# A change to a kernel

A Trainium2 kernel in raw Bass. Each change is traced through the code before it is run; then its result is given, and at the end why.

## The inputs

From the reference program:

~~~python
kernel_name = 'mk_recurrent_d1_jaxref_r4_871e61'
~~~

The reference program's inputs, by name, type and shape:

~~~text
L0_attn_x: float32 [4, 2048, 256]
L0_attn_Wq: float32 [256, 256]
L0_attn_bq: float32 [256]
L0_attn_lnq_g: float32 [256]
L0_attn_lnq_b: float32 [256]
L0_attn_Wk: float32 [256, 256]
L0_attn_bk: float32 [256]
L0_attn_lnk_g: float32 [256]
L0_attn_lnk_b: float32 [256]
L0_attn_Wv: float32 [256, 256]
L0_attn_bv: float32 [256]
L0_attn_lnv_g: float32 [256]
L0_attn_lnv_b: float32 [256]
L0_attn_Wphi_q: float32 [256, 256]
L0_attn_bphi_q: float32 [256]
L0_attn_Wphi_k: float32 [256, 256]
L0_attn_bphi_k: float32 [256]
L0_attn_lna_g: float32 [256]
L0_attn_lna_b: float32 [256]
L0_attn_W1: float32 [256, 1024]
L0_attn_b1: float32 [1024]
L0_attn_W2: float32 [1024, 256]
L0_attn_b2: float32 [256]
L0_attn_gamma: float32 []
L0_attn_conv_w: float32 [256, 16, 5]
L0_attn_conv_b: float32 [256]
L0_ffn_ln1_weight: float32 [256]
L0_ffn_ln1_bias: float32 [256]
L0_ffn_ln2_weight: float32 [256]
L0_ffn_ln2_bias: float32 [256]
L0_ffn_qkv_weight: float32 [384, 256]
L0_ffn_proj_weight: float32 [256, 256]
L0_ffn_router_weight: float32 [16, 256]
L0_ffn_moe_w1: float32 [16, 512, 256]
L0_ffn_moe_w2: float32 [16, 256, 512]
~~~

## The kernel

This version passes the check below. Parts that the changes do not touch are left out, as marked.

~~~python
from contextlib import ExitStack
import concourse.bass as bass
from concourse import mybir
F32 = mybir.dt.float32
F32R = mybir.dt.float32r
BF16 = mybir.dt.bfloat16
I32 = mybir.dt.int32
U32 = mybir.dt.uint32
ALU = mybir.AluOpType
ACT = mybir.ActivationFunctionType
AX_X = mybir.AxisListType.X
P = 128
S, NB, E = 4, 2048, 256
HALVES = E // P
T = S * NB
TILES = T // P
BT = NB // P
H, D = 16, 16
KVH, REP = 4, 4
QKV = E + 2 * KVH * D
MLP = 1024
NX, FFN = 16, 512
# ... lines 23 to 25 left out
EPS = 1e-5
# ... lines 27 to 29 left out
class Step:
    def __init__(self, half, odd):
        self.half, self.odd, self.n = half, odd, half * 2 + odd
    def back(self, lag):
        turn = self.odd - lag
        return Step(self.half + turn // 2, turn % 2)
def turns(eng, count, lag, body, reach):
    lead = (reach + 1) // 2
    for t in range(2 * lead):
        body(Step(t // 2, t % 2))
    with eng.Fori(lead, count // 2) as half:
        body(Step(half, 0))
        body(Step(half, 1))
    for t in range(count, count + lag):
        body(Step(t // 2, t % 2))
def exists(step, count):
    return not isinstance(step.n, int) or 0 <= step.n < count
def later(step, k):
    return not isinstance(step.n, int) or step.n >= k
def hold(eng, sem, value, passed):
    eng.wait_ge(sem, value)
    if not isinstance(value, int):
        eng.sem_inc(passed, 1)
class Chain:
    def __init__(self, eng, sem, base=0, passed=None):
        self.eng, self.sem, self.base, self.passed, self.done = eng, sem, base, passed, 0
    def __call__(self, ins, held=None):
        ins.then_inc(self.sem, 1)
        self.done += 1
        value = self.base + self.done
        if self.passed or held:
            hold(self.eng, self.sem, value, self.passed or held)
        else:
            self.eng.wait_ge(self.sem, value)
    def also(self, ins):
        ins.then_inc(self.sem, 1)
        self.done += 1
# ... lines 67 to 75 left out
        mm = pe.matmul(dst, lo, mhi, start=False, stop=end)
    return mm
def build(nc, a, out):
    nc.disable_value_cache = True
    ctx = ExitStack()
    with ctx:
        def sb(name, shape, dt=F32, into=ctx):
            return into.enter_context(nc.sbuf_tensor(name, shape, dt))
# ... lines 84 to 91 stand in the diff
        buf_d = nc.dram_tensor("buf_d", (SLOTS, E), F32).ap()
        h2_d = nc.dram_tensor("h2_d", (SLOTS + P, E), F32).ap()
        ident = sb("ident", [P, P])
# ... lines 95 to 100 left out
        neg_half = sb("neg_half", [P, 4])
        ln1w, ln1b = sb("ln1w", [P, HALVES]), sb("ln1b", [P, HALVES])
        ln2w, ln2b = sb("ln2w", [P, HALVES]), sb("ln2b", [P, HALVES])
# ... lines 104 to 119 left out
        front_only = ExitStack()
        tri = sb("tri", [P, P], BF16, into=front_only)
        ones_b = sb("ones_b", [P, P], BF16, into=front_only)
# ... lines 123 to 131 stand in the diff
        zero_row, zero_fill = sem("zero_row"), sem("zero_fill")
        with ExitStack() as own:
# ... lines 134 to 137 left out
            brow_lo = sb("brow_lo", [1, ROWS], F32R, own)
            brow_hi = sb("brow_hi", [1, ROWS], F32R, own)
# ... lines 140 to 146 stand in the diff
                sem("sums_made"), sem("rows_split"), sem("row_two"))
# ... lines 148 to 153 stand in the diff
                def _(pool):
                    pool.memset(wconv[:], 0.0).then_inc(conv_blank, 1)
# ... lines 156 to 163 stand in the diff
                    step(pool.memset(one_col[:], 1.0))
                    step(pool.affine_select(out=ident[:], in_=ident[:], compare_op=ALU.is_equal, fill=0.0,
# ... lines 166 to 194 left out
                @block.sync
# ... lines 196 to 202 stand in the diff
                    load(wphi[:, 0], a["Wphi_q"].rearrange("(j p) n -> p j n", p=P))
                    load(wphi[:, 1], a["Wphi_k"].rearrange("(j p) n -> p j n", p=P))
                    load(w1[:], a["W1"].rearrange("(j p) n -> p j n", p=P))
# ... lines 206 to 214 left out
                    for g in range(H):
                        c = D * (g % 8)
                        sp.dma_start(wconv[c:c + D, g // 8, :, c:c + D], a["conv_t"][g]).then_inc(conv_in, 16)
# ... lines 218 to 226 left out
                def _(act):
                    def load(dst, name):
                        with nc.allow_non_contiguous_dma(reason="vectors down the partitions"):
                            act.dma_start(dst, col(a[name])).then_inc(loaded, 16)
                    for dst, name in ((ln1w[:], "ln1_weight"), (ln1b[:], "ln1_bias"), (ln2w[:], "ln2_weight"),
# ... lines 232 to 234 left out
                                      (b1c[:], "b1")):
# ... lines 236 to 241 stand in the diff
                    act.wait_ge(sums_made, 1)
                    for j in range(HALVES):
                        step(act.activation(w1[:, j], w1[:, j], ACT.Copy, scale=lna[:, 0, j:j + 1]))
# ... lines 245 to 255 stand in the diff
                                      start=j == 0, stop=j == 1)
                    for j in range(HALVES):
                        pe.matmul(bank[3][0:1, 0:E], lnk[:, 1, j:j + 1], wphi[:, 1, j], start=j == 0, stop=j == 1)
                    for n in range(MLP // P):
                        for j in range(HALVES):
# ... lines 261 to 266 stand in the diff
                    dve.wait_ge(loaded, 16 * LOADS)
                    dve.wait_ge(router_in, 16)
                    dve.wait_ge(masks_made, 1)
# ... lines 270 to 275 stand in the diff
                    step(dve.tensor_tensor(phiq_bias[:], bank[2][:, 0:HALVES], bphi[:, 0], ALU.add))
                    step(dve.tensor_tensor(brow[:, ROW_PHIK:ROW_PHIK + E], bank[3][0:1, 0:E], extra[:, 0:E], ALU.add))
                    step(dve.tensor_tensor(b1c[:], bank[4][:, 0:MLP // P], b1c[:], ALU.add))
# ... lines 279 to 287 stand in the diff
                    dve.wait_ge(wa_high, 1)
                    dve.tensor_tensor(wa_s[1][:], wa[:], wa_s[0][:], ALU.subtract).then_inc(wa_high, 1)
                    dve.wait_ge(act_step, 4)
# ... lines 291 to 305 stand in the diff
            score = sb("score", [P, S, H, S], F32, own)
            shifted = sb("shifted", [P, S, H, S], F32, own)
            prob = sb("prob", [P, S, H, S], F32, own)
            top = sb("top", [P, S * H], F32, own)
            total = sb("total", [P, S * H], F32, own)
            attt = sb("attt", [P, HALVES, S * P], F32, own)
            after = [sb(f"after{p}", [P, S, E], F32, own) for p in range(2)]
            stats2 = sb("stats2", [P, S, 6], F32, own)
# ... lines 314 to 320 stand in the diff
            xn1_made = sem("xn1_made")
            xn_turned, xnt_made = sem("xn_turned"), sem("xnt_made")
            qkv_done, qkv_even, qkv_odd = sem("qkv_done"), sem("qkv_even"), sem("qkv_odd")
            mha_step, score_ready, exp_done, prob_made = sem("mha_step"), sem("score_ready"), sem("exp_done"), sem("prob_made")
# ... lines 325 to 335 stand in the diff
            def sums_of(s):
                return bank[6 + s // 2][:, s % 2 * E:(s % 2 + 1) * E]
            with nc.Block() as block:
                @block.sync
                def _(sp):
                    def turn(t):
                        if exists(t, BT):
                            if later(t, 2):
                                sp.wait_ge(xn_made, t.n * S - S)
                            sp.dma_start(x[t.odd][:], rows_of(a["x"], t)).then_inc(x_in[t.odd], 16)
# ... lines 346 to 348 left out
                        if exists(t, BT):
                            sp.wait_ge(after_made, t.n * 2 + 2)
                            sp.dma_start(rows_of(after_d, t), after[t.odd][:]).then_inc(after_out[t.odd], 16)
                            sp.wait_ge(ln2_made, t.n * S + S)
                            sp.dma_start(rows_of(ln2_d, t), ln2[t.odd][:]).then_inc(ln2_out[t.odd], 16)
# ... lines 354 to 356 left out
                    sp.wait_ge(zero_fill, 16 * NX)
                @block.gpsimd
                def _(pool):
                    def inverse_root(out_, var, eps, step, tmp):
# ... lines 361 to 379 stand in the diff
                            hold(pool, a_mv, t.n * S + S, pool_passed)
                            step = Chain(pool, a_norm, t.n * A_NORM, pool_passed)
# ... lines 382 to 458 stand in the diff
                            act.wait_ge(a_mv, t.n * S + S)
                            if later(t, 2):
                                act.wait_ge(after_out[t.odd], t.half * 16)
                            for k in range(2):
                                act.activation(after[t.odd][:, 2 * k:2 * k + 2].rearrange("p s e -> p (s e)"), bank[6 + k][:],
                                               ACT.Copy).then_inc(after_made, 1)
# ... lines 465 to 467 left out
                        t = t0.back(2)
                        if exists(t, BT):
# ... lines 470 to 480 stand in the diff
                        for j in range(HALVES):
                            for s in range(S):
# ... lines 483 to 505 stand in the diff
                            if later(t, 1):
                                pe.wait_ge(attt_made, t.n * 2)
                            pe.wait_ge(weighed_made, t.n * 7 + 7)
                            for j in range(HALVES):
                                for i, (s, u) in enumerate(PAIRS):
                                    part = early[t.odd][:, i] if i < 3 else weighed[:, i - 3]
# ... lines 512 to 517 stand in the diff
                                    mm = pe.matmul(bank[6 + s // 2][:, s % 2 * E:(s % 2 + 1) * E], attt[:, j, s * P:(s + 1) * P],
# ... lines 519 to 559 stand in the diff
                    dve.wait_ge(masked_out, 1)
# ... lines 561 to 568 left out
                    def front_stats(t):
                        dve.wait_ge(x_in[t.odd], t.half * 16 + 16)
                        moments([x[t.odd][:, s] for s in range(S)], stats, mv[t.odd], x_stats, x_mv, t)
                    def residual(t):
                        dve.wait_ge(proj_done, t.n * 2 + 2)
# ... lines 574 to 580 stand in the diff
                        dve.wait_ge(qkv_odd, t.n * 2 + 2)
                        step = Chain(dve, mha_step, t.n * MHA)
                        if later(t, 1):
                            dve.wait_ge(mha_step, t.n * MHA)
                        for i, (s, u) in enumerate(PAIRS):
                            key = q[:, u, E:E + KVH * D].rearrange("p (g d) -> p g d", d=D).unsqueeze(2).to_broadcast((P, KVH, REP, D))
                            mul = dve.tensor_tensor(prod[:, i].rearrange("p (g r d) -> p g r d", r=REP, d=D),
                                                    q[:, s, 0:E].rearrange("p (g r d) -> p g r d", r=REP, d=D), key, ALU.mult)
                        step(mul)
                        return step
                    def scores(t, step):
                        for s in range(S):
                            first = PAIRS.index((s, 0))
                            red = dve.tensor_reduce(score[:, s, :, 0:s + 1].rearrange("p h u -> p u h"),
                                                    prod[:, first:first + s + 1].rearrange("p u (h d) -> p u h d", d=D), AX_X, ALU.add)
                        step(red)
                        step(dve.tensor_reduce(top[:], score[:].rearrange("p s h u -> p (s h) u"), AX_X, ALU.max))
                        dve.tensor_tensor(shifted[:].rearrange("p s h u -> p (s h) u"), score[:].rearrange("p s h u -> p (s h) u"),
                                          top[:].unsqueeze(2).to_broadcast((P, S * H, S)), ALU.subtract).then_inc(score_ready, 1)
                    def weigh(t, step):
                        dve.wait_ge(exp_done, t.n + 1)
                        flat = prob[:].rearrange("p s h u -> p (s h) u")
                        step(dve.tensor_reduce(total[:], flat, AX_X, ALU.add))
                        step(dve.reciprocal(total[:], total[:]))
                        dve.tensor_tensor(flat, flat, total[:].unsqueeze(2).to_broadcast((P, S * H, S)), ALU.mult).then_inc(prob_made, 1)
                        dve.wait_ge(prob_made, t.n + 1)
# ... lines 607 to 613 stand in the diff
                                prob[:, s, :, u].rearrange("p (g r) -> p g r", r=REP).unsqueeze(3).to_broadcast((P, KVH, REP, D)),
# ... lines 615 to 637 stand in the diff
            chosen = sb("chosen", [P, TILES, NX], BF16, own)
            counts = sb("counts", [TILES, NX], F32, own)
            before = sb("before", [TILES, TILES, NX], BF16, own)
# ... lines 641 to 655 left out
            with nc.Block() as block:
# ... lines 657 to 671 left out
                def _(act):
                    act.wait_ge(route_step, SHIFTED)
                    act.activation(odds[:], logit, ACT.Exp).then_inc(odds_made, 1)
                    act.wait_ge(route_step, SECOND + 1)
                    act.activation(second[:], second[:], ACT.Exp).then_inc(second_made, 1)
# ... lines 677 to 737 left out
            sem("conv_done"), sem("c_stats"), sem("c_mv"), sem("c_norm"), sem("an_made"), sem("res_step"))
# ... lines 739 to 745 stand in the diff
        F_CHUNKS = MLP // P
# ... lines 747 to 759 left out
        def attend(first, scatters):
# ... lines 761 to 763 left out
            with ExitStack() as mem:
# ... lines 765 to 847 left out
                with nc.Block() as block:
                    @block.sync
                    def _(sp):
# ... lines 851 to 857 left out
                        def load_tile(job):
                            p = job % 2
                            if job >= 2:
                                sp.wait_ge(scattered[p], 32 * (rounds(job) - 1))
                            sp.dma_start(lt[p][:], tile(ln2_d, job)).then_inc(lt_in[p], 16)
# ... lines 863 to 924 left out
                    def _(pool):
                        pool.memset(vn[:, :, :, P:P + 1].rearrange("p i j c -> p (i j) c"), 1.0).then_inc(vn_ones, 1)
                        def inverse_root(n, mv_, step):
                            width = n[0].shape[-1]
                            step.also(pool.tensor_scalar(n[3], mv_[0], -1.0, None, ALU.mult))
                            step(pool.tensor_scalar(n[2], mv_[1], EPS, None, ALU.add))
                            step(pool.tensor_tensor(n[0], n[2], neg_half[:, 0:width], ALU.pow))
                            step(pool.tensor_tensor(n[1], n[3], n[0], ALU.mult))
# ... lines 933 to 936 left out
                        def scatter(job):
                            p = job % 2
                            pool.wait_ge(lt_in[p], 16 * rounds(job))
                            for k in range(2):
                                pool.indirect_dma_start(buf_d, bass.IndirectOffsetOnAxis(to_row[:, job, k:k + 1], axis=0),
                                                        lt[p][:], None, bounds_check=SLOTS - 1,
                                                        oob_is_err=False).then_inc(scattered[p], 16)
# ... lines 944 to 992 left out
                    def _(act):
                        def silu(job):
                            act.wait_ge(job_mixed, job + 1)
                            act.activation(picked[job % RING][:, 1], picked[job % RING][:, 0], ACT.Tanh, scale=0.5).then_inc(job_silu, 1)
                        def norm_x(b, i):
# ... lines 998 to 1000 left out
                            act.activation(xnb[:, i], xa[g % 2][:, k], ACT.Identity,
                                           bias=xnorm[g % 2][:, 1, k:k + 1], scale=xnorm[g % 2][:, 0, k:k + 1]).then_inc(axn_made, 1)
# ... lines 1003 to 1006 left out
                        def first_loop(b, i):
                            if i < BT:
# ... lines 1009 to 1013 left out
                                act.activation(xtile[i % 2][0].rearrange("p j c -> p (j c)"), bank[X_BANK][:, 0:E], ACT.Copy).then_inc(xt_high, 1)
# ... lines 1015 to 1019 left out
                            if 0 <= k < BT:
# ... lines 1021 to 1026 left out
                                for r in range(3):
# ... lines 1028 to 1032 left out
                                    act.activation(dst, src, ACT.Identity, bias=n[:, 1, r:r + 1],
                                                   scale=n[:, 0, r:r + 1]).then_inc(qkvn_made, 1)
# ... lines 1035 to 1046 left out
                        def phi_q(b, g):
                            act.wait_ge(phiq_done, b * (2 * GROUPS) + 2 * g + 2)
                            for j in range(HALVES):
                                act.activation(tq[:, j, g * GROUP * P:(g + 1) * GROUP * P], bank[PHI_BANKS[g][j]][:], ACT.Tanh,
                                               bias=phiq_bias[:, j:j + 1]).then_inc(tq_made, 1)
# ... lines 1052 to 1621 left out
~~~

## The check

Each version is built for the chip and then run in the instruction-level simulator with its race detector on. The run must end, and the outputs must be finite and agree with the reference within bounds. A version can fail by a data race, a semaphore race, a deadlock, NaN or inf, wrong values, a read of memory that it has not written, or a refusal by the build. The simulator fills memory that was never written with NaN and refuses most reads of bytes that still belong to an earlier tile. The race detector takes semaphore waits and drains, with what follows from them, as order. Queue order serves between TensorE's matmuls and transposes, except in the row-tile case below; on another engine it does not order a compute instruction's write after an earlier compute instruction's read, whatever the distance. It also counts as data races, when nothing orders them, two engines on one PSUM bank and 32-partition quadrant, reads included; two matmuls from different row tiles of one tiling mode into one bank and quadrant; and two Pool instructions in which different Q7 cores both read or both write the same 16 partitions, the cores being counted from each operand's start partition. A wait on an engine's compute instruction covers its earlier compute instructions. Most reads of SBUF or PSUM bytes last written under another tensor's name are refused, padding included.

## Change 1, to the kernel above

~~~diff
--- before.py
+++ after.py
@@ -84,8 +84,7 @@
         def sem(name):
             return ctx.enter_context(nc.semaphore(name))
         bank = [ctx.enter_context(nc.psum_tensor(f"bank{i}", [P, 512], F32)) for i in range(8)]
-        dve_passed, pool_passed, pe_passed, sp_passed, act_passed = (
-            sem("dve_passed"), sem("pool_passed"), sem("pe_passed"), sem("sp_passed"), sem("act_passed"))
+        dve_passed, pool_passed = sem("dve_passed"), sem("pool_passed")
         ln2_d = nc.dram_tensor("ln2_d", (T, E), F32).ap()
         after_d = nc.dram_tensor("after_d", (T, E), F32).ap()
         s_d = nc.dram_tensor("s_d", (T, E), F32).ap()
@@ -123,9 +122,10 @@
         earlier = sb("earlier", [TILES, TILES], BF16, into=front_only)
         rank_e = sb("rank_e", [P, NX], into=front_only)
         one_col = sb("one_col", [P, 1], into=front_only)
-        wqkv = sb("wqkv", [P, HALVES, QKV], into=front_only)
+        wqkv = sb("wqkv", [P, HALVES, QKV + NX], into=front_only)
         wproj = sb("wproj", [P, HALVES, E], into=front_only)
-        wrouter = sb("wrouter", [P, HALVES, P], into=front_only)
+        wrouter = sb("wrouter", [P, HALVES, NX], into=front_only)
+        wproj_router = sb("wproj_router", [P, HALVES, NX], into=front_only)
         router_bias = sb("router_bias", [P, NX], into=front_only)
         logits = sb("logits", [P, S, BT, NX], into=front_only)
         zeros = sb("zeros", [P, CAP // P, E], into=front_only)
@@ -140,7 +140,8 @@
             extra = sb("extra", [1, 4 * E], F32, own)
             gamma = sb("gamma", [P, 1], F32, own)
             ones_f = sb("ones_f", [P, P], F32, own)
-            bcast = sb("bcast", [P, 2, HALVES, P], F32, own)
+            bcast = sb("bcast", [P, 3, HALVES, P], F32, own)
+            wproj_t = sb("wproj_t", [P, HALVES, E], F32, own)
             masks_made, loaded, pool_step = sem("masks_made"), sem("loaded"), sem("pool_step")
             conv_blank, conv_in = sem("conv_blank"), sem("conv_in")
             sums_made, rows_split, row_two = (
@@ -148,6 +149,8 @@
             act_step, w1_split, wa_high = sem("act_step"), sem("w1_split"), sem("wa_high")
             zeroed, phi_zero, router_in = sem("zeroed"), sem("phi_zero"), sem("router_in")
             setup_step, rows_blank = sem("setup_step"), sem("rows_blank")
+            wproj_turned, wproj_t_made, router_middled, wproj_routed = (
+                sem("wproj_turned"), sem("wproj_t_made"), sem("router_middled"), sem("wproj_routed"))
             LOADS = 33
             with nc.Block() as block:
                 @block.gpsimd
@@ -156,8 +159,7 @@
                     pool.memset(brow2[:].bitcast(F32), 0.0).then_inc(rows_blank, 1)
                     pool.memset(zeros[:], 0.0).then_inc(zeroed, 1)
                     step = Chain(pool, pool_step)
-                    step(pool.memset(wrouter[:], 0.0))
-                    pool.dma_start(wrouter[:, :, 0:NX], a["router_t"].rearrange("(j p) n -> p j n", p=P)).then_inc(router_in, 16)
+                    pool.dma_start(wrouter[:], a["router_t"].rearrange("(j p) n -> p j n", p=P)).then_inc(router_in, 16)
                     for t in (ident, diag, headmask, headmask_t, tri, earlier, ones_f, ones_b):
                         step(pool.memset(t[:], 1.0))
                     step(pool.memset(neg_half[:], -0.5))
@@ -196,7 +198,7 @@
                 def _(sp):
                     def load(dst, src):
                         sp.dma_start(dst, src).then_inc(loaded, 16)
-                    load(wqkv[:], a["qkv_t"].rearrange("(j p) n -> p j n", p=P))
+                    load(wqkv[:, :, 0:QKV], a["qkv_t"].rearrange("(j p) n -> p j n", p=P))
                     load(wproj[:], a["proj_t"].rearrange("(j p) n -> p j n", p=P))
                     for i, name in enumerate(("Wq", "Wk", "Wv")):
                         load(wa[:, :, i * E:(i + 1) * E], a[name].rearrange("(j p) n -> p j n", p=P))
@@ -236,6 +238,8 @@
                         load(dst, name)
                     act.wait_ge(loaded, 16 * LOADS)
                     act.activation(phik_zero[:], bphi[:, 1], ACT.Tanh).then_inc(phi_zero, 1)
+                    act.wait_ge(wproj_turned, 1)
+                    act.activation(wproj_t[:].rearrange("p c m -> p (c m)"), bank[5][:], ACT.Copy).then_inc(wproj_t_made, 1)
                     step = Chain(act, act_step)
                     step(act.activation(w2_s[0][:], w2[:], ACT.Copy))
                     act.activation(wa_s[0][:], wa[:], ACT.Copy).then_inc(wa_high, 1)
@@ -245,11 +249,16 @@
                     step(act.activation(w1_s[0][:], w1[:], ACT.Copy))
                 @block.tensor
                 def _(pe):
-                    pe.wait_ge(setup_step, 5)
+                    pe.wait_ge(setup_step, 7)
+                    for c in range(HALVES):
+                        for m in range(HALVES):
+                            mm = pe.transpose(bank[5][:, c * E + m * P:c * E + (m + 1) * P], wproj[:, m, c * P:(c + 1) * P], ident[:])
+                    mm.then_inc(wproj_turned, 1)
                     for j in range(HALVES):
-                        pe.matmul(bank[0][:, 0:QKV], bcast[:, 0, j], wqkv[:, j], start=j == 0, stop=j == 1)
-                    for j in range(HALVES):
-                        pe.matmul(bank[1][:, 0:P], bcast[:, 1, j], wrouter[:, j], start=j == 0, stop=j == 1)
+                        pe.matmul(bank[0][:, 0:QKV], bcast[:, 0, j], wqkv[:, j, 0:QKV], start=j == 0, stop=j == 1)
+                    for k in range(2):
+                        for j in range(HALVES):
+                            pe.matmul(bank[1][:, k * NX:(k + 1) * NX], bcast[:, 1 + k, j], wrouter[:, j], start=j == 0, stop=j == 1)
                     for n in range(HALVES):
                         for j in range(HALVES):
                             pe.matmul(bank[2][:, n:n + 1], wphi[:, 0, j, n * P:(n + 1) * P], lnq[:, 1, j:j + 1],
@@ -261,6 +270,13 @@
                             last = pe.matmul(bank[4][:, n:n + 1], w1[:, j, n * P:(n + 1) * P], lna[:, 1, j:j + 1],
                                              start=j == 0, stop=j == 1)
                     last.then_inc(sums_made, 1)
+                    pe.wait_ge(wproj_t_made, 1)
+                    pe.wait_ge(router_middled, HALVES)
+                    for m in range(HALVES):
+                        for c in range(HALVES):
+                            mm = pe.matmul(bank[6][:, m * NX:(m + 1) * NX], wproj_t[:, c, m * P:(m + 1) * P], wqkv[:, c, QKV:QKV + NX],
+                                           start=c == 0, stop=c == 1)
+                    mm.then_inc(wproj_routed, 1)
                 @block.vector
                 def _(dve):
                     step = Chain(dve, setup_step)
@@ -270,6 +286,7 @@
                     for j in range(HALVES):
                         step(dve.tensor_scalar(bcast[:, 0, j], ones_f[:], ln1b[:, j:j + 1], ln1w[:, j:j + 1], ALU.mult, ALU.subtract))
                         step(dve.tensor_scalar(bcast[:, 1, j], ones_f[:], ln2b[:, j:j + 1], None, ALU.mult))
+                        step(dve.tensor_scalar(bcast[:, 2, j], ones_f[:], ln2w[:, j:j + 1], None, ALU.mult))
                     step(dve.tensor_copy(one_rows[:], ones_f[:]))
                     dve.wait_ge(sums_made, 1)
                     step(dve.tensor_copy(router_bias[:], bank[1][:, 0:NX]))
@@ -279,9 +296,11 @@
                     step(dve.tensor_scalar(brow[:, ROW_CONV:ROW_CONV + E], extra[:, E:2 * E], gamma[0:1, 0:1], None, ALU.mult))
                     step(dve.tensor_tensor(brow[:, ROW_OUT:ROW_OUT + E], extra[:, 2 * E:3 * E], extra[:, 3 * E:4 * E], ALU.add))
                     for j in range(HALVES):
-                        for w, g in ((wqkv, ln1w), (wrouter, ln2w)):
-                            step(dve.tensor_scalar(w[:, j], w[:, j], g[:, j:j + 1], None, ALU.mult))
-                        step(dve.scalar_tensor_tensor(wqkv[:, j], bank[0][:, 0:QKV], 1.0 / E, wqkv[:, j], ALU.mult, ALU.add))
+                        step(dve.tensor_scalar(wrouter[:, j], wrouter[:, j], ln2w[:, j:j + 1], None, ALU.mult))
+                        dve.scalar_tensor_tensor(wqkv[:, j, QKV:QKV + NX], bank[1][:, NX:2 * NX], -1.0 / E, wrouter[:, j],
+                                                 ALU.mult, ALU.add).then_inc(router_middled, 1)
+                        step(dve.tensor_scalar(wqkv[:, j, 0:QKV], wqkv[:, j, 0:QKV], ln1w[:, j:j + 1], None, ALU.mult))
+                        step(dve.scalar_tensor_tensor(wqkv[:, j, 0:QKV], bank[0][:, 0:QKV], 1.0 / E, wqkv[:, j, 0:QKV], ALU.mult, ALU.add))
                     dve.tensor_copy(brow_hi[:], brow[:]).then_inc(rows_split, 1)
                     dve.wait_ge(rows_split, 1)
                     dve.tensor_tensor(brow_lo[:], brow[:], brow_hi[:], ALU.subtract).then_inc(rows_split, 1)
@@ -291,15 +310,17 @@
                     dve.tensor_tensor(w1_s[1][:], w1[:], w1_s[0][:], ALU.subtract).then_inc(w1_split, 1)
                     dve.wait_ge(phi_zero, 1)
                     step(dve.tensor_scalar(phik_zero[:], phik_zero[:], 1.0, None, ALU.add))
+                    dve.wait_ge(wproj_routed, 1)
+                    step(dve.tensor_copy(wproj_router[:].rearrange("p m n -> p (m n)"), bank[6][:, 0:HALVES * NX]))
         with ExitStack() as own:
             x = [sb(f"x{p}", [P, S, E], F32, own) for p in range(2)]
             xn = [sb(f"xn{p}", [P, S, E], F32, own) for p in range(2)]
             stats = sb("stats", [P, S, 6], F32, own)
             mv = [sb(f"mv{p}", [P, S, 2], F32, own) for p in range(2)]
-            norm = [sb(f"norm{p}", [P, 8, S], F32, own) for p in range(2)]
+            norm = [sb(f"norm{p}", [P, 10, S], F32, own) for p in range(2)]
             xn1 = sb("xn_twice", [P, S, E], F32, own)
             xnt = sb("xnt", [P, HALVES, S * P], F32, own)
-            qkv = [sb(f"qkv{p}", [P, S, QKV], F32, own) for p in range(2)]
+            qkv = [sb(f"qkv{p}", [P, S, QKV + NX], F32, own) for p in range(2)]
             prod = sb("prod", [P, 10, E], F32, own)
             weighed = sb("weighed", [P, 7, E], F32, own)
             early = [sb(f"early{p}", [P, 3, E], F32, own) for p in range(2)]
@@ -314,7 +335,9 @@
             mv2 = [sb(f"mv2{p}", [P, S, 2], F32, own) for p in range(2)]
             norm2 = [sb(f"norm2{p}", [P, 4, S], F32, own) for p in range(2)]
             ln2 = [sb(f"ln2{p}", [P, S, E], F32, own) for p in range(2)]
-            ln2t = sb("ln2t", [P, HALVES, S * P], F32, own)
+            own_logit = [sb(f"own_logit{p}", [P, S, NX], F32, own) for p in range(2)]
+            att_logit = sb("att_logit", [P, S, NX], F32, own)
+            both_logit = sb("both_logit", [P, S, NX], F32, own)
             PAIRS = [(s, t) for s in range(S) for t in range(s + 1)]
             x_in = [sem("x_in0"), sem("x_in1")]
             x_stats, x_mv, x_norm, xn_made = sem("x_stats"), sem("x_mv"), sem("x_norm"), sem("xn_made")
@@ -325,11 +348,11 @@
             weighed_made = sem("weighed_made")
             att_turned, attt_made, proj_done, after_made = sem("att_turned"), sem("attt_made"), sem("proj_done"), sem("after_made")
             a_stats, a_mv, a_norm, ln2_made = sem("a_stats"), sem("a_mv"), sem("a_norm"), sem("ln2_made")
-            ln2_turned, ln2t_made, router_done = sem("ln2_turned"), sem("ln2t_made"), sem("router_done")
-            xn_used, logit_made = sem("xn_used"), sem("logit_made")
+            own_logit_made, att_logit_made, router_done = sem("own_logit_made"), sem("att_logit_made"), sem("router_done")
+            xn_used, logit_step = sem("xn_used"), sem("logit_step")
             ln2_out, after_out = [sem("ln2_out0"), sem("ln2_out1")], [sem("after_out0"), sem("after_out1")]
             masked_out = sem("masked_out")
-            X_NORM, A_NORM = 8, 4
+            X_NORM, A_NORM, LOGIT = 10, 4, 2
             MHA = 6
             def rows_of(dram, step):
                 return dram.rearrange("(s b p) e -> p b s e", s=S, p=P)[:, bass.ds(step.n, 1)].rearrange("p b s e -> p (b s) e")
@@ -361,19 +384,46 @@
                         step(pool.tensor_scalar(tmp, var, eps, None, ALU.add))
                         step(pool.tensor_tensor(out_, tmp, neg_half[:, 0:S], ALU.pow))
                     def turn(t0):
+                        t = t0.back(2)
+                        if exists(t, BT):
+                            pool.wait_ge(x_norm, t.n * X_NORM + X_NORM)
+                            pool.wait_ge(qkv_even, t.n * 2 + 2)
+                            if later(t, 2):
+                                pool.wait_ge(logit_step, t.n * LOGIT - LOGIT)
+                            pool.wait_ge(qkv_odd, t.n * 2 + 2)
+                            pool.tensor_tensor(own_logit[t.odd][:], qkv[t.odd][:, :, QKV:QKV + NX],
+                                               norm[t.odd][:, 9].unsqueeze(2).to_broadcast((P, S, NX)), ALU.mult).then_inc(own_logit_made, 1)
                         t = t0
                         if exists(t, BT):
                             mean, var = mv[t.odd][:, :, 0], mv[t.odd][:, :, 1]
                             n = norm[t.odd]
+                            if later(t, 2):
+                                pool.wait_ge(own_logit_made, t.n - 1)
+                                pool.wait_ge(xn_made, t.n * S - S)
                             hold(pool, x_mv, t.n * S + S, pool_passed)
                             step = Chain(pool, x_norm, t.n * X_NORM, pool_passed)
-                            inverse_root(n[:, 0], var, EPS, step, n[:, 3])
-                            step(pool.tensor_tensor(n[:, 4], mean, n[:, 0], ALU.mult))
-                            step(pool.tensor_scalar(n[:, 1], n[:, 4], -1.0, None, ALU.mult))
-                            step(pool.tensor_tensor(n[:, 5], n[:, 0], n[:, 0], ALU.mult))
-                            step(pool.tensor_tensor(n[:, 6], n[:, 5], var, ALU.mult))
-                            inverse_root(n[:, 2], n[:, 6], EPS, step, n[:, 7])
+                            step(pool.tensor_scalar(n[:, 4], var, 1.0 + EPS, EPS * EPS, ALU.mult, ALU.add))
+                            step(pool.tensor_tensor(n[:, 2], n[:, 4], neg_half[:, 0:S], ALU.pow))
+                            step(pool.tensor_scalar(n[:, 5], mean, -1.0, None, ALU.mult))
+                            step(pool.tensor_tensor(n[:, 6], n[:, 5], n[:, 2], ALU.mult))
+                            step(pool.tensor_scalar(n[:, 3], n[:, 6], 1.0, None, ALU.add))
+                            inverse_root(n[:, 0], var, EPS, step, n[:, 7])
+                            step(pool.tensor_tensor(n[:, 1], n[:, 5], n[:, 0], ALU.mult))
+                            step(pool.tensor_tensor(n[:, 8], n[:, 4], n[:, 2], ALU.mult))
+                            step(pool.tensor_tensor(n[:, 9], n[:, 8], n[:, 0], ALU.mult))
                         t = t0.back(2)
+                        if exists(t, BT):
+                            pool.wait_ge(prob_made, t.n + 1)
+                            if later(t, 1):
+                                pool.wait_ge(att_turned, t.n * 2)
+                            for i, (s, u) in enumerate(PAIRS[3:]):
+                                value = qkv[t.odd][:, u, E + KVH * D:QKV].rearrange("p (g d) -> p g d", d=D)
+                                pool.tensor_tensor(
+                                    weighed[:, i].rearrange("p (g r d) -> p g r d", r=REP, d=D),
+                                    value.unsqueeze(2).to_broadcast((P, KVH, REP, D)),
+                                    prob[:, s, :, u].rearrange("p (g r) -> p g r", r=REP).unsqueeze(3).to_broadcast((P, KVH, REP, D)),
+                                    ALU.mult).then_inc(weighed_made, 1)
+                        t = t0.back(3)
                         if exists(t, BT):
                             mean, var = mv2[t.odd][:, :, 0], mv2[t.odd][:, :, 1]
                             n = norm2[t.odd]
@@ -382,77 +432,65 @@
                             inverse_root(n[:, 0], var, EPS, step, n[:, 2])
                             step(pool.tensor_tensor(n[:, 3], mean, n[:, 0], ALU.mult))
                             step(pool.tensor_scalar(n[:, 1], n[:, 3], -1.0, None, ALU.mult))
-                        t = t0.back(1)
-                        if exists(t, BT):
-                            pool.wait_ge(prob_made, t.n + 1)
-                            if later(t, 1):
-                                pool.wait_ge(att_turned, t.n * 2)
-                            for i, (s, u) in enumerate(PAIRS[3:]):
-                                value = qkv[t.odd][:, u, E + KVH * D:].rearrange("p (g d) -> p g d", d=D)
-                                pool.tensor_tensor(
-                                    weighed[:, i].rearrange("p (g r d) -> p g r d", r=REP, d=D),
-                                    value.unsqueeze(2).to_broadcast((P, KVH, REP, D)),
-                                    prob[:, s, :, u].rearrange("p (g r) -> p g r", r=REP).unsqueeze(3).to_broadcast((P, KVH, REP, D)),
-                                    ALU.mult).then_inc(weighed_made, 1)
-                    turns(pool, BT, 2, turn, 4)
+                            hold(pool, att_logit_made, t.n + 1, pool_passed)
+                            hold(pool, own_logit_made, t.n + 1, pool_passed)
+                            step = Chain(pool, logit_step, t.n * LOGIT, pool_passed)
+                            step(pool.tensor_tensor(both_logit[:], own_logit[t.odd][:], att_logit[:], ALU.add))
+                            step(pool.tensor_tensor(logits[:, :, bass.ds(t.n, 1), :].rearrange("p s b n -> p (s b) n"), both_logit[:],
+                                                    n[:, 0].unsqueeze(2).to_broadcast((P, S, NX)), ALU.mult))
+                    turns(pool, BT, 3, turn, 5)
                 @block.scalar
                 def _(act):
                     def keep_qkv(t, s):
                         act.wait_ge(qkv_done, t.n * S + s + 1)
-                        act.activation(qkv[t.odd][:, s], bank[5 - s % 2][:, 0:QKV], ACT.Copy).then_inc(qkv_even, 1)
+                        act.activation(qkv[t.odd][:, s], bank[5 - s % 2][:, 0:QKV + NX], ACT.Copy).then_inc(qkv_even, 1)
                     def turn(t0):
-                        t = t0.back(3)
-                        if exists(t, BT):
-                            act.wait_ge(ln2_turned, t.n + 1)
+                        t = t0
+                        if exists(t, BT):
+                            act.wait_ge(x_norm, t.n * X_NORM + X_NORM)
+                            if later(t, 1):
+                                act.wait_ge(xn_turned, t.n)
+                            for s in range(S):
+                                act.activation(xn1[:, s], x[t.odd][:, s], ACT.Identity,
+                                               bias=norm[t.odd][:, 3, s:s + 1], scale=norm[t.odd][:, 2, s:s + 1]).then_inc(xn1_made, 1)
+                        t = t0.back(2)
+                        if exists(t, BT):
                             if later(t, 1):
                                 act.wait_ge(router_done, t.n)
-                            for j in range(HALVES):
-                                act.activation(ln2t[:, j], bank[j][:], ACT.Copy).then_inc(ln2t_made, 1)
-                        t = t0.back(2)
-                        if exists(t, BT):
-                            if later(t, 1):
-                                act.wait_ge(proj_done, t.n * 2)
                             for j in range(HALVES):
                                 act.wait_ge(att_turned, t.n * 2 + j + 1)
                                 act.activation(attt[:, j], bank[2 + j][:], ACT.Copy).then_inc(attt_made, 1)
                         t = t0
                         if exists(t, BT):
-                            act.wait_ge(x_norm, t.n * X_NORM + 4)
+                            act.wait_ge(xn_turned, t.n + 1)
+                            if later(t, 1):
+                                act.wait_ge(qkv_done, t.n * S)
+                            for j in range(HALVES):
+                                act.activation(xnt[:, j], bank[j][:], ACT.Copy).then_inc(xnt_made, 1)
+                        t = t0.back(1)
+                        if exists(t, BT):
+                            act.wait_ge(score_ready, t.n + 1)
+                            if later(t, 1):
+                                act.wait_ge(weighed_made, t.n * 7)
+                            act.activation(prob[:], shifted[:], ACT.Exp, scale=float(D) ** -0.5).then_inc(exp_done, 1)
+                        t = t0
+                        if exists(t, BT):
                             if later(t, 2):
                                 act.wait_ge(xn_used, t.n - 1)
                             for s in range(S):
                                 act.activation(xn[t.odd][:, s], x[t.odd][:, s], ACT.Identity,
                                                bias=norm[t.odd][:, 1, s:s + 1], scale=norm[t.odd][:, 0, s:s + 1]).then_inc(xn_made, 1)
-                            act.wait_ge(x_norm, t.n * X_NORM + X_NORM)
-                            act.wait_ge(xn_made, t.n * S + S)
+                        t = t0.back(2)
+                        if exists(t, BT):
+                            act.wait_ge(router_done, t.n + 1)
                             if later(t, 1):
-                                act.wait_ge(xn_turned, t.n)
-                            for s in range(S):
-                                act.activation(xn1[:, s], xn[t.odd][:, s], ACT.Identity, bias=one_col[:, 0:1],
-                                               scale=norm[t.odd][:, 2, s:s + 1]).then_inc(xn1_made, 1)
-                        t = t0.back(1)
-                        if exists(t, BT):
-                            act.wait_ge(score_ready, t.n + 1)
-                            if later(t, 1):
-                                act.wait_ge(weighed_made, t.n * 7)
-                            act.activation(prob[:], shifted[:], ACT.Exp, scale=float(D) ** -0.5).then_inc(exp_done, 1)
-                        t = t0
-                        if exists(t, BT):
-                            act.wait_ge(xn_turned, t.n + 1)
-                            if later(t, 1):
-                                act.wait_ge(qkv_done, t.n * S)
-                            for j in range(HALVES):
-                                act.activation(xnt[:, j], bank[j][:], ACT.Copy).then_inc(xnt_made, 1)
-                        t = t0.back(3)
-                        if exists(t, BT):
-                            act.wait_ge(router_done, t.n + 1)
-                            act.activation(logits[:, :, bass.ds(t.n, 1), :].rearrange("p s b n -> p (s b) n"),
-                                           bank[4][:].rearrange("p (s n) -> p s n", s=S)[:, :, 0:NX], ACT.Copy).then_inc(logit_made, 1)
+                                act.wait_ge(logit_step, t.n * LOGIT)
+                            act.activation(att_logit[:].rearrange("p s n -> p (s n)"), bank[4][:, 0:S * NX], ACT.Copy).then_inc(att_logit_made, 1)
                         t = t0
                         if exists(t, BT):
                             if later(t, 2):
                                 act.wait_ge(mha_step, t.n * MHA - MHA)
-                                act.wait_ge(weighed_made, t.n * 7 - 7)
+                                act.wait_ge(own_logit_made, t.n - 1)
                             keep_qkv(t, 0)
                         t = t0.back(2)
                         if exists(t, BT):
@@ -470,11 +508,10 @@
                             act.wait_ge(a_norm, t.n * A_NORM + A_NORM)
                             if later(t, 2):
                                 act.wait_ge(ln2_out[t.odd], t.half * 16)
-                                act.wait_ge(ln2_turned, t.n - 1)
                             for s in range(S):
                                 act.activation(ln2[t.odd][:, s], sums_of(s), ACT.Identity,
                                                bias=norm2[t.odd][:, 1, s:s + 1], scale=norm2[t.odd][:, 0, s:s + 1]).then_inc(ln2_made, 1)
-                    turns(act, BT, 3, turn, 5)
+                    turns(act, BT, 2, turn, 4)
                 @block.tensor
                 def _(pe):
                     def turned(src, banks, done):
@@ -483,23 +520,6 @@
                                 last = pe.transpose(banks[j][:, s * P:(s + 1) * P], src[:, s, j * P:(j + 1) * P], ident[:])
                         last.then_inc(done, 1)
                     def turn(t0):
-                        t = t0.back(2)
-                        if exists(t, BT):
-                            pe.wait_ge(xn_made, t.n * S + S)
-                            if later(t, 1):
-                                pe.wait_ge(ln2_made, t.n * S)
-                            for k in range(2):
-                                mm = pe.matmul(bank[6 + k][:], ident[:], xn[t.odd][:, 2 * k:2 * k + 2].rearrange("p s e -> p (s e)"),
-                                               start=True, stop=False)
-                            mm.then_inc(xn_used, 1)
-                        t = t0.back(3)
-                        if exists(t, BT):
-                            pe.wait_ge(ln2_made, t.n * S + S)
-                            if exists(t.back(-2), BT):
-                                pe.wait_ge(xnt_made, t.back(-2).n * 2 + 2)
-                            else:
-                                pe.wait_ge(xnt_made, BT * 2)
-                            turned(ln2[t.odd], bank[0:2], ln2_turned)
                         t = t0.back(2)
                         if exists(t, BT):
                             pe.wait_ge(mha_step, t.n * MHA + MHA)
@@ -512,6 +532,21 @@
                                     last = pe.matmul(bank[2 + j][:, s * P:(s + 1) * P], part[:, j * P:(j + 1) * P], ident[:],
                                                      start=u == 0, stop=u == s)
                                 last.then_inc(att_turned, 1)
+                            pe.wait_ge(xn_made, t.n * S + S)
+                            if later(t, 1):
+                                pe.wait_ge(ln2_made, t.n * S)
+                            for k in range(2):
+                                mm = pe.matmul(bank[6 + k][:], ident[:], xn[t.odd][:, 2 * k:2 * k + 2].rearrange("p s e -> p (s e)"),
+                                               start=True, stop=False)
+                            mm.then_inc(xn_used, 1)
+                        t = t0
+                        if exists(t, BT):
+                            pe.wait_ge(xn1_made, t.n * S + S)
+                            if later(t, 1):
+                                pe.wait_ge(xnt_made, t.n * 2)
+                            turned(xn1, bank[0:2], xn_turned)
+                        t = t0.back(2)
+                        if exists(t, BT):
                             for j in range(HALVES):
                                 pe.wait_ge(attt_made, t.n * 2 + j + 1)
                                 for s in range(S):
@@ -519,41 +554,28 @@
                                                    wproj[:, j], start=False, stop=s % 2 == 1 and j == 1)
                                     if s % 2 and j:
                                         mm.then_inc(proj_done, 1)
-                        t = t0
-                        if exists(t, BT):
-                            pe.wait_ge(xn1_made, t.n * S + S)
-                            if later(t, 3):
-                                pe.wait_ge(ln2t_made, t.n * 2 - 4)
+                            if exists(t.back(-1), BT):
+                                pe.wait_ge(qkv_odd, t.back(-1).n * 2 + 2)
                             if later(t, 1):
-                                pe.wait_ge(xnt_made, t.n * 2)
-                            turned(xn1, bank[0:2], xn_turned)
-                        t = t0.back(3)
-                        if exists(t, BT):
-                            pe.wait_ge(ln2t_made, t.n * 2 + 2)
-                            if exists(t.back(-2), BT):
-                                pe.wait_ge(qkv_odd, t.back(-2).n * 2 + 2)
-                            else:
-                                pe.wait_ge(qkv_odd, BT * 2)
-                            if later(t, 1):
-                                pe.wait_ge(logit_made, t.n)
+                                pe.wait_ge(att_logit_made, t.n)
                             for s in range(S):
                                 for j in range(HALVES):
-                                    mm = pe.matmul(bank[4][:, s * P:(s + 1) * P], ln2t[:, j, s * P:(s + 1) * P], wrouter[:, j],
+                                    mm = pe.matmul(bank[4][:, s * NX:(s + 1) * NX], attt[:, j, s * P:(s + 1) * P], wproj_router[:, j],
                                                    start=j == 0, stop=j == 1)
                             mm.then_inc(router_done, 1)
                         t = t0
                         if exists(t, BT):
                             pe.wait_ge(xnt_made, t.n * 2 + 2)
                             for s in range(S):
-                                if s == 1 and later(t, 3):
-                                    pe.wait_ge(logit_made, t.n - 2)
+                                if s == 1 and later(t, 2):
+                                    pe.wait_ge(att_logit_made, t.n - 1)
                                 if s >= 2 or later(t, 1):
                                     pe.wait_ge(qkv_odd if s % 2 else qkv_even, t.n * 2 + s // 2)
                                 for j in range(HALVES):
-                                    mm = pe.matmul(bank[5 - s % 2][:, 0:QKV], xnt[:, j, s * P:(s + 1) * P], wqkv[:, j],
+                                    mm = pe.matmul(bank[5 - s % 2][:, 0:QKV + NX], xnt[:, j, s * P:(s + 1) * P], wqkv[:, j],
                                                    start=j == 0, stop=j == 1)
                                 mm.then_inc(qkv_done, 1)
-                    turns(pe, BT, 3, turn, 5)
+                    turns(pe, BT, 2, turn, 4)
                 @block.vector
                 def _(dve):
                     dve.memset(score[:], -1e30).then_inc(masked_out, 1)
@@ -574,7 +596,7 @@
                         moments([sums_of(s) for s in range(S)], stats2, mv2[t.odd], a_stats, a_mv, t)
                     def keep_qkv(t, s):
                         dve.wait_ge(qkv_done, t.n * S + s + 1)
-                        dve.tensor_copy(qkv[t.odd][:, s], bank[5 - s % 2][:, 0:QKV]).then_inc(qkv_odd, 1)
+                        dve.tensor_copy(qkv[t.odd][:, s], bank[5 - s % 2][:, 0:QKV + NX]).then_inc(qkv_odd, 1)
                     def products(t):
                         q = qkv[t.odd]
                         dve.wait_ge(qkv_even, t.n * 2 + 2)
@@ -607,7 +629,7 @@
                         if later(t, 2):
                             dve.wait_ge(att_turned, t.n * 2 - 2)
                         for i, (s, u) in enumerate(PAIRS[:3]):
-                            value = qkv[t.odd][:, u, E + KVH * D:].rearrange("p (g d) -> p g d", d=D)
+                            value = qkv[t.odd][:, u, E + KVH * D:QKV].rearrange("p (g d) -> p g d", d=D)
                             mul = dve.tensor_tensor(
                                 early[t.odd][:, i].rearrange("p (g r d) -> p g r d", r=REP, d=D),
                                 value.unsqueeze(2).to_broadcast((P, KVH, REP, D)),
@@ -615,23 +637,24 @@
                                 ALU.mult)
                         step(mul)
                     def turn(t0):
+                        t = t0.back(2)
+                        if exists(t, BT):
+                            keep_qkv(t, 3)
+                            mha = products(t)
+                            scores(t, mha)
                         if exists(t0, BT):
                             front_stats(t0)
-                        if exists(t0.back(1), BT):
-                            keep_qkv(t0.back(1), 3)
-                        if exists(t0.back(1), BT):
-                            mha = products(t0.back(1))
-                        if exists(t0.back(1), BT):
-                            scores(t0.back(1), mha)
-                        if exists(t0.back(2), BT):
-                            residual(t0.back(2))
-                        if exists(t0.back(1), BT):
-                            weigh(t0.back(1), mha)
+                        if exists(t, BT):
+                            weigh(t, mha)
                             assert mha.done == MHA, mha.done
-                        if exists(t0, BT):
-                            if later(t0, 2):
-                                dve.wait_ge(weighed_made, t0.n * 7 - 7)
-                            keep_qkv(t0, 1)
+                        if exists(t0.back(3), BT):
+                            residual(t0.back(3))
+                        t = t0.back(1)
+                        if exists(t, BT):
+                            if later(t, 2):
+                                dve.wait_ge(weighed_made, t.n * 7 - 7)
+                                dve.wait_ge(own_logit_made, t.n - 1)
+                            keep_qkv(t, 1)
                     turns(dve, BT, 3, turn, 5)
         with ExitStack() as own:
             hot = [sb(f"hot{k}", [P, TILES, NX], F32, own) for k in range(2)]
@@ -739,7 +762,7 @@
         an_turned, ant_made, up_done, gel_made, down_done, s_made = (
             sem("an_turned"), sem("ant_made"), sem("up_done"), sem("gel_made"), sem("down_done"), sem("s_made"))
         s_out = [sem("s_out0"), sem("s_out1")]
-        lt_in, scattered, where_made = [sem("lt_in0"), sem("lt_in1")], [sem("scattered0"), sem("scattered1")], sem("where_made")
+        lt_in, scattered = [sem("lt_in0"), sem("lt_in1")], [sem("scattered0"), sem("scattered1")]
         ant_high, gel_split = sem("ant_high"), sem("gel_split")
         vn_ones = sem("vn_ones")
         ends_zero = sem("ends_zero")
~~~

### Trace

1. Hunks in order.
- Semaphores `pe_passed`, `sp_passed`, `act_passed` go.
- `wqkv` gains NX columns, `wrouter` shrinks to NX, `wproj_router` is new. Setup gets a third `bcast` plane, `wproj_t` and four semaphores.
- Pool setup drops the `wrouter` memset, and the load of `wqkv` is narrowed to 0:QKV.
- ACT copies bank 5 to `wproj_t`.
- PE waits `setup_step` 7, transposes `wproj` into bank 5, makes two sums in bank 1 and a product in bank 6.
- DVE builds router columns in `wqkv` and copies bank 6 out.
- Main block: `norm` has 10 rows, `qkv` is 400 wide, `ln2t` goes, and three logit buffers come.
- Pool, ACT, PE and DVE turns are reordered. DVE attention moves to lag 2 and its residual to lag 3; Pool's second norm moves to lag 3.
- `where_made` goes.

2. Setup counts. DVE makes three steps per j plus `one_rows`: 2*3+1 = 7, the value PE awaits; before it was 2*2+1 = 5. DVE waits `loaded`, `router_in` and `masks_made` before those steps, so `wproj`, `wrouter` and `ident` are covered for the transposes. LOADS is unaffected, since `wrouter` counts on `router_in`.

3. Is `wrouter` or the tail of `wqkv` read unwritten? The DMA fills all [P,2,16] of `wrouter`. `wqkv[:, j, QKV:QKV + NX]` is written by `scalar_tensor_tensor` with `router_middled`, and PE waits for HALVES of it before the bank 6 matmuls. The earlier bank 0 matmuls read only 0:QKV. The later wide reads are in the next block. Closed.

4. Setup cycle? PE transposes, ACT copies (`wproj_turned`), PE reaches `sums_made`, DVE makes `router_middled`, PE makes `wproj_routed`, and DVE copies last. ACT's new wait needs only the first PE group. No cycle. Bank 5 is PE then ACT, bank 6 PE then DVE, each with a wait; DVE reads banks 0 and 1 after `sums_made` while PE is in bank 6.

5. Algebra. The transpose of `wproj[:, m, c*P..]` at column c*256+m*128 gives `wproj_t[n, c, k]`, so bank 6 holds proj_t times Rc. Rc is router*ln2w minus its column mean, so a vector of ones times Rc is 0 and the +1 in `xn1` vanishes. With v = var, n4 = v(1+EPS)+EPS² and n2 = n4^-0.5, which equals the product of both roots. n9 = n4*n2*n0 is the inverse of the second root, turning `xn1`@Rc into `xn`@Rc. n3 = 1 - mean*n2 and n1 = -mean*n0. The sum, times the LN2 root, is the old logit without bias; `router_bias` still comes from bank 1 columns 0:16. The steps count 1,2,3,4,5, then two, then three: 10 = X_NORM, and rows 0 to 9 fit.

6. Operands. A matmul of 400 fp32 columns fits the 512 of one bank, the limit in the Trainium skill's PSUM page. Pool's new operands are all SBUF, so that page's ban on GpSimd in PSUM is kept. The bank 4 router groups are consecutive, each closed before the next `start`, so clearing the bank's bits harms no open sum. `wqkv` grows 128 bytes and `ln2t` frees 4 KiB; setup grows about 3 KiB against a total that is not printed.

7. `qkv` reuse. ACT's `keep_qkv(T,0)` now waits `mha_step` and `own_logit_made`, not `weighed_made`. Can it overwrite values that Pool's `weighed(T-2)` still reads? Pool issues those after `own_logit(T-2)`, so that semaphore is not enough. Earlier in the same ACT turn, however, `attt(T-2)` waits `att_turned`, and PE made that after `weighed_made` at (T-2)*7+7. For T=4: `att_turned` 6, behind `weighed_made` 21. Closed transitively. DVE's own write waits `weighed_made` and `own_logit_made` directly, and its own reads are awaited through `step(mul)`.

8. `norm` reuse at T: Pool waits `own_logit_made` T-1 and `xn_made` (T-1)*S, so both readers of tile T-2 are done; `xn1` precedes `xn` on ACT. `x`: SP's wait on `xn_made` covers the new `xn1` read too. `mv`: `xn` follows the full `x_norm` wait, so the reload of `x` and then DVE are behind Pool's reads.

9. Logit buffers. `own_logit(t)` waits `logit_step` 2t-2, so tile t-2 is consumed. `att_logit(t)` waits 2t, so tile t-1. `both_logit` is reused only after the chain's own wait. Pool's reads of `own_logit` and `att_logit` sit behind the two `hold` calls. Closed.

10. Bank 4 is shared by qkv odd (DVE) and the router (ACT). Router(T-2) waits `qkv_odd` for both of T-1 and `att_logit_made` T-2; qkv(T,1) waits `att_logit_made` T-1. At T=2: `qkv_odd` 4, and then qkv s=1 waits 1. At T=17, `back(-1)` does not exist, but T=16 already waited `qkv_odd` 32. Banks 6 and 7: identity(T-2) waits `ln2(T-3)`, behind the DVE moments. Banks 0 and 1 wait `xnt_made`, banks 2 and 3 `attt_made`.

11. `attt` reuse: ACT waits `router_done` t, which follows the projection on PE, so the dropped `proj_done` wait is covered. `prob`: exp(T-1) waits `weighed_made`, and `score_ready`, which follows DVE's early products. `xn`: `xn_used` T-1 still guards it.

12. Deadlock, middle turn T=8. ACT exp(7) needs DVE turn 9's first part, which needs DVE turn 8's end: weigh(6), residual(5), keep(7,1). Exp(6) was in ACT turn 7; proj(5) and qkv(7) are PE turn 7. PE qkv(7,3) waits keep(7,1), and residual(5) ahead of it needs PE's earlier projection only. ACT turn 7's `after(5)` and `ln2(5)` need DVE turn 8 and Pool turn 8. Pool turn 8 needs x_mv(8), prob(6) and att_logit(5), all earlier. No cycle among the four.

13. First trips. T=0: qkv(0,3) waits `qkv_odd` 1, made in DVE turn 1 after front_stats(1); `x` 1 loads without a wait on `xn`. Last: DVE and Pool run to turn 18 (lag 3), so residual(15) and logits(15) exist; ACT turn 17 waits for residual(15). Symbolic turns start at 6 for lag 3 and 4 for lag 2, where every `later` holds.

14. SP. Does a store block a load? SP's lag stands in left-out lines. With lag 3, turn 8 stores tile 5, ready from DVE turn 8 after front_stats(8), whose `x` was loaded just before: open. With lag 2, storing tile 6 before loading x(9) would wait on residual(6), in DVE turn 9 behind front_stats(9), a cycle. The printed lines do not settle the lag.

15. Forecast. No printed line shows a race, a missing writer or wrong algebra. The riskiest new access is ACT's overwrite of `qkv`, closed by the `att_turned` wait in the same turn. SP's unseen lag is the remaining risk, as a hang. A pass is likeliest.

Verdict before the run: it passes the check (chance of passing: 73 in 100).

### Result

The version passed the check.

## Why change 1 passed

A near version deadlocked:

~~~text
DeadlockException: Deadlock detected!
simulate(): machine quiescent with 46 timeline(s) still parked — deadlock:
  core 0 I-1355: parked on SemWait { wait: SyncWait { sync_type: semaphore, id: 128, ant_name: Some("x_norm"), wait_mode: sem_ge_imm, wait_value: Some(30), wait_reg: None }, receive_overhead_ns: 4 }
  core 0 I-1847: parked on SemWait { wait: SyncWait { sync_type: semaphore, id: 140, ant_name: Some("weighed_made"), wait_mode: sem_ge_imm, wait_value: Some(7), wait_reg: None }, receive_overhead_ns: 29 }
[cut]
~~~

From that version to this one:

~~~diff
--- before.py
+++ after.py
@@ -385,12 +385,21 @@
                         step(pool.tensor_tensor(out_, tmp, neg_half[:, 0:S], ALU.pow))
                     def turn(t0):
+                        t = t0.back(2)
+                        if exists(t, BT):
+                            pool.wait_ge(x_norm, t.n * X_NORM + X_NORM)
+                            pool.wait_ge(qkv_even, t.n * 2 + 2)
+                            if later(t, 2):
+                                pool.wait_ge(logit_step, t.n * LOGIT - LOGIT)
+                            pool.wait_ge(qkv_odd, t.n * 2 + 2)
+                            pool.tensor_tensor(own_logit[t.odd][:], qkv[t.odd][:, :, QKV:QKV + NX],
+                                               norm[t.odd][:, 9].unsqueeze(2).to_broadcast((P, S, NX)), ALU.mult).then_inc(own_logit_made, 1)
                         t = t0
                         if exists(t, BT):
                             mean, var = mv[t.odd][:, :, 0], mv[t.odd][:, :, 1]
                             n = norm[t.odd]
-                            hold(pool, x_mv, t.n * S + S, pool_passed)
                             if later(t, 2):
                                 pool.wait_ge(own_logit_made, t.n - 1)
                                 pool.wait_ge(xn_made, t.n * S - S)
+                            hold(pool, x_mv, t.n * S + S, pool_passed)
                             step = Chain(pool, x_norm, t.n * X_NORM, pool_passed)
                             step(pool.tensor_scalar(n[:, 4], var, 1.0 + EPS, EPS * EPS, ALU.mult, ALU.add))
@@ -430,9 +439,4 @@
                             step(pool.tensor_tensor(logits[:, :, bass.ds(t.n, 1), :].rearrange("p s b n -> p (s b) n"), both_logit[:],
                                                     n[:, 0].unsqueeze(2).to_broadcast((P, S, NX)), ALU.mult))
-                        t = t0.back(2)
-                        if exists(t, BT):
-                            pool.wait_ge(x_norm, t.n * X_NORM + X_NORM)
-                            pool.tensor_tensor(own_logit[t.odd][:], qkv[t.odd][:, :, QKV:QKV + NX],
-                                               norm[t.odd][:, 9].unsqueeze(2).to_broadcast((P, S, NX)), ALU.mult).then_inc(own_logit_made, 1)
                     turns(pool, BT, 3, turn, 5)
                 @block.scalar
~~~

The easiest place to break is Pool's reuse of `norm[t.odd]`. Before it rewrites the rows for tile T, it runs `pool.wait_ge(own_logit_made, t.n - 1)`, which means `own_logit` of tile T-2 is done. Pool itself makes that increment, in the turn's `t0.back(2)` part, so the order inside a single turn decides the case.

Here the `own_logit` block opens `turn`. At turn 2, tile 0's product raises `own_logit_made` to 1, and then the wait for 1 passes. The product's inputs are in reach: `qkv_odd` 2 comes from DVE's `keep_qkv(t, 3)`, which opens DVE's turn 2 ahead of `front_stats`. From tile 2 on it also needs `logit_step` at 2t-2, made in Pool's previous turn.

The near version issued the same product at the end of the turn. At turn 2, Pool waited for `own_logit_made` 1 while the only increment stood behind that wait in its own stream. Tile 2's norm was never made, so `x_norm` never reached 30, and tile 0's later `weighed` products never raised `weighed_made` to 7. The message shows both values. The rule comes from the code: an in-order stream cannot pass a wait that only its own later instruction meets. The message confirms the stall.

On a chip. No chip run of this version is shown, and a pass in the simulator leaves that open.

The trace in hindsight. The forecast was right. Steps 7 to 11 close the reuse of `qkv`, `norm`, the logit buffers and the banks with correct counts. The decisive place was touched only in step 8, which takes the `own_logit_made` wait as protection and does not ask where Pool issues the increment. Step 12 lists what Pool turn 8 needs, but leaves out `own_logit` of tile 6 with its waits on `x_norm` 70, `qkv_even` 14 and `qkv_odd` 14. So the cycle that the near version met was not tested, and step 15 named another access as the riskiest. Step 14 rested on left-out SP lines; the pass rules out the blocking lag-2 order it described.

To carry over. When a reordered software pipeline makes an engine wait on a semaphore that the same engine increments for an older tile, check at the first guarded turn (here 2) that the increment is issued before the wait in that engine's stream.
